# A change to a kernel

A Trainium2 kernel in raw Bass. Each change is traced through the code before it is run; then its result is given, and at the end why.

## The inputs

The reference program's inputs, by name, type and shape:

~~~text
x: float32 [2, 2048, 512]
cond_1024: float32 [2, 512]
L0_cond_Wx: float32 [512, 512]
L0_cond_Wh: float32 [512, 512]
L0_cond_b: float32 [512]
L0_ffn_w1: float32 [2048, 512]
L0_ffn_b1: float32 [2048]
L0_ffn_w2: float32 [512, 2048]
L0_ffn_b2: float32 [512]
~~~

## The kernel

This version passes the check below. Parts that the changes do not touch are left out, as marked.

~~~python
from contextlib import ExitStack
import concourse.bass as bass
from concourse import mybir
ALU = mybir.AluOpType
ACT = mybir.ActivationFunctionType
F32 = mybir.dt.float32
BF16 = mybir.dt.bfloat16
F16 = mybir.dt.float16
U16 = mybir.dt.uint16
I16 = mybir.dt.int16
I32 = mybir.dt.int32
AX_X = mybir.AxisListType.X
AX_XY = mybir.AxisListType.XY
AX_XYZ = mybir.AxisListType.XYZ
P = 128
BATCH, T, D, F = 2, 2048, 512, 2048
KT = D // P
FT = F // P
COLS = P
CHUNKS = COLS // BATCH
STEPS = T // CHUNKS
# ... lines 22 to 27 left out
WH_SCALE = 256.0
SEAM_TOL = 2.0 ** -17
GTOK = 512
NTOK = BATCH * T
GROUPS = NTOK // GTOK
# ... lines 33 to 36 left out
HALF = GTOK // 2
# ... lines 38 to 44 left out
KEPT, SPILL = 4, 3
LAST = 4
HELD = (8, 9, 10, 11)
PLACE = {0: 0, 1: 1, 2: 2, 3: 3, 5: 0, 6: 1, 7: 2}
SPILLED = (5, 6, 7)
TURNS = (1, 5, 6, 7, 3, 0, 2, LAST)
TOKENS = (5, 3, 6, 4, 7, 0, 1, 2)
def tokens(g):
    return TOKENS[g]
STORED_AT = {1: 1, 5: 0, 6: 3, 7: 0, 3: 3, 0: 0, 2: 2}
Q_SLOT = {6: 5, 7: 4, 3: 0, 0: 1, 2: 2, LAST: 6}
AHEAD = 2
assert GROUPS == KEPT + SPILL + 1
QUARTERS = 4
# ... lines 59 to 64 stand in the diff
BESIDE_FIX = {4: (0, 3), 5: (3, 6), 6: (6, 9), 7: (9, 12), 8: (12, 15), 9: (15, 18),
              10: (18, 20), 11: (20, 23), 12: (23, 26)}
def holder_of(i):
    before = [e for e in range(i) if FIRST_BANK[e] == FIRST_BANK[i]]
    return before[-1] if before else None
# ... lines 70 to 72 left out
LATE = HELD[0]
SCALED_PAIRS = (GROUPS - 1) * PAIRS + LATE // 2
EPS = 1e-8
ROUND = 1.5 * 2.0 ** 23
ACT_MAX = 255.0
# ... lines 78 to 80 left out
HQ_RING = 8
OWN = (0, 4, 8, 12)
Y_RING = KT
# ... lines 84 to 89 left out
def rnn_ffn_program(nc, xT, h0T, wx, wh, bT, w1, b1T, w2, b2T, ident, yT):
    with ExitStack() as ctx:
        def sb(name, shape, dt):
            return ctx.enter_context(nc.sbuf_tensor(name, shape, dt))
        def sem(name):
            return ctx.enter_context(nc.semaphore(name))
# ... lines 96 to 98 left out
        def part(at, words, dtype=F32):
            area = arena[:, at:at + words]
            return area if dtype == F32 else area.bitcast(dtype)
# ... lines 102 to 127 left out
        keep_words = FT * GTOK
        keep_at = xw_words + D - keep_words
        assert keep_at + KEPT * keep_words == work + keep_words
        keep_flat = part(keep_at, KEPT * keep_words)
        keep = keep_flat.rearrange("p (g f t) -> p g f t", g=KEPT, f=FT)
        rings = work + keep_words
        hidden = part(rings, HQ_RING * GTOK // 2, U16).rearrange("p (r t) -> p r t", r=HQ_RING)
        hq = part(rings, HQ_RING * GTOK // 2, F16).rearrange("p (r t) -> p r t", r=HQ_RING)
        q_second_ints = part(rings, KT * GTOK // 2, U16).rearrange("p (k t) -> p k t", k=KT)
        q_second = part(rings, KT * GTOK // 2, F16).rearrange("p (k t) -> p k t", k=KT)
        first_at = xw_words + D
        assert first_at == keep_at + STORED_AT[TURNS[0]] * keep_words
        q_first_ints = part(first_at, KT * GTOK // 2, U16).rearrange("p (k t) -> p k t", k=KT)
        q_first = part(first_at, KT * GTOK // 2, F16).rearrange("p (k t) -> p k t", k=KT)
        u_own = part(rings + HQ_RING * GTOK // 2, GTOK, I16).rearrange(
# ... lines 143 to 149 stand in the diff
        w1_words = sb("w1_words", [P, KT * F // 2], F32)
        w1t = w1_words[:, :].bitcast(F16).rearrange("p (k f) -> p k f", k=KT)
        wx_sums = w1_words[:, 0:4 * 2 * HALF].rearrange("p (i k n) -> p i k n", i=4, k=2)
        w2t = sb("w2t", [P, FT, D], F16)
        w1_ints = w2t
        x_done = x_in[:, X_ORDER[2]:X_ORDER[2] + 2]
# ... lines 156 to 161 stand in the diff
            return last_keep[:, last_at(f):last_at(f) + 2, :]
        spill = nc.dram_tensor("spill", (SPILL, P, keep_words), F32, kind="Internal").ap()
        id32 = sb("id32", [P, P], F32)
        ones = sb("ones", [1, P], F32)
        b_sb = sb("b_sb", [P, KT], F32)
# ... lines 167 to 187 left out
        s_hid_inv = sb("s_hid_inv", [P, 1], F32)
# ... lines 189 to 195 left out
        scale1 = sb("scale1", [P, FT], F32)
        bias1 = sb("bias1", [P, FT], F32)
        s2 = sb("s2", [P, KT], F32)
        s2_inv = sb("s2_inv", [P, KT], F32)
        s2_bits = sb("s2_bits", [P, KT], F32)
        bq2 = sb("bq2", [P, KT], F32)
        t2 = sb("t2", [P, KT], F32)
        bank = ctx.enter_context(nc.psum_tensor("bank", [P, 8, 512], F32))
# ... lines 204 to 273 left out
        spilled = [sem(f"spilled{n}") for n in range(QUARTERS)]
        fetched = [sem(f"fetched{n}") for n in range(QUARTERS)]
# ... lines 276 to 278 left out
        hid_spread = sem("hid_spread")
        sums_scale_ready = sem("sums_scale_ready")
        scales1_ready = sem("scales1_ready")
        scales2_ready = sem("scales2_ready")
# ... lines 283 to 293 stand in the diff
        xT_v = xT.rearrange("(k p) (g t) -> g p k t", p=P, t=GTOK)
        yT_v = yT.rearrange("(k p) (g t) -> g k p t", p=P, t=GTOK)
        xTk_v = xT.rearrange("(k p) (g t) -> g k p t", p=P, t=GTOK)
        w1_v = w1.rearrange("(i a p) d -> i p a d", a=4, p=P)
# ... lines 298 to 300 left out
        def while_flagged(engine, flag, repair, then):
            with engine.If(flag != 0):
                with engine.Fori(1, CHUNKS) as r:
# ... lines 304 to 323 left out
        block = ctx.enter_context(nc.Block())
        @block.sync
        def _(sp):
# ... lines 327 to 331 left out
            def load_x(i, par, first=False):
                if not first:
                    sp.wait_ge(x_landed[par], (i - 2) * 8 if par == 0 else (i - 1) * 8)
                nc.sync.dma_start(x_in[:, X_ORDER[i]], xT_v[X_ORDER[i]]).then_inc(x_landed[par], 16)
            def load_w(g, par, piece):
                sp.wait_ge(w_in_free, g + 1)
                nc.sync.dma_start(*piece).then_inc(w_landed[par], 16)
# ... lines 339 to 355 left out
            sp.wait_ge(product[3], GROUPS - 1)
            sp.wait_ge(w_in_free, 2 + KT)
            for n in range(FT):
                nc.sync.dma_start_transpose(w1t[:, :, n * P:(n + 1) * P],
                                            w1_ints[:, n, :]).then_inc(w1_turned, 16)
            sp.wait_ge(w1_turned, 16 * FT)
            sp.wait_ge(w_in_free, 2 + 2 * KT)
            for i in range(KT):
                nc.sync.dma_start_transpose(w2t[:, :, i * P:(i + 1) * P],
                                            w2_ints[:, i, :]).then_inc(w2_turned, 16)
            piece = keep_words // QUARTERS
            per = PAIRS // QUARTERS
            for s, g in enumerate(SPILLED):
                for n in range(QUARTERS):
                    sp.wait_ge(acc_kept, ACC_RING + TURNS.index(g) * PAIRS + (n + 1) * per)
                    if s > 0:
                        sp.wait_ge(spilled[n], 16 * s)
# ... lines 373 to 406 stand in the diff
        def _(pool):
            nc.gpsimd.dma_start(states[:, 0, :, 0:BATCH], h0T).then_inc(h0_in, 16)
            nc.gpsimd.dma_start(b1_sb[:, :], b1T).then_inc(b12_in, 16)
            nc.gpsimd.dma_start(b2_sb[:, :], b2T).then_inc(b12_in, 16)
            nc.gpsimd.memset(ones[:, :], 1.0).then_inc(ones_set, 1)
            nc.gpsimd.memset(ones_col[:, :], 1.0).then_inc(ones_set, 1)
            def x_sums(i):
# ... lines 414 to 416 left out
                elif i > 2:
# ... lines 418 to 420 left out
                done = 4 * (i - 1)
                nc.gpsimd.tensor_tensor(x_sum(i, 1), x_part(i, 0, 1), x_part(i, 0, 0),
                                        ALU.subtract).then_inc(x_sums_ready, 1)
                pool.wait_ge(x_sums_ready, done + 1)
                nc.gpsimd.tensor_tensor(x_sum(i, 3), x_part(i, 1, 1), x_part(i, 0, 1),
                                        ALU.subtract).then_inc(x_sums_ready, 1)
                nc.gpsimd.tensor_tensor(x_sum(i, 2), x_part(i, 1, 1), x_sum(i, 1),
                                        ALU.subtract).then_inc(x_sums_ready, 1)
                pool.wait_ge(x_sums_ready, done + 3)
                nc.gpsimd.tensor_tensor(x_sum(i, 4), x_part(i, 1, 0), x_sum(i, 2),
                                        ALU.subtract).then_inc(x_sums_ready, 1)
# ... lines 432 to 442 stand in the diff
            pe.sem_inc(acc_kept, ACC_RING)
            pe.sem_inc(hq_used, HQ_RING)
            pe.sem_inc(y_ready, Y_RING)
            pe.sem_inc(y_half, 1)
            def idle_products(n, at, weights, source):
                for _ in range(n):
                    nc.tensor.matmul(bank[:, at, :], weights, source, start=True, stop=True)
            pe.wait_ge(idle_set, 1)
            idle_products(IDLE_START, 7, idle_in[:, 0:P], idle_in)
            def half_product(n, at, weights, x_half, first=False):
                for k in range(2):
                    for j in range(2):
                        mm = nc.tensor.matmul(bank[:, at, j * HALF:(j + 1) * HALF],
                                              weights[:, k, j * P:(j + 1) * P], x_half[:, k, :],
                                              start=(first and j == 0 and k == 0), stop=(k == 1),
                                              skip_group_check=True)
# ... lines 459 to 470 left out
            def guess_step(s):
                n = s - (STEPS - GUESS)
                pe.wait_ge(guess_laid, n)
                for j in range(KT):
                    for k in range(KT):
                        if j == 0 and k % 2 == 0:
                            pe.wait_ge(guess_ready, 2 * (n - 1) + k // 2 + 1)
                        mm = nc.tensor.matmul(guess_bank(s, j), wh_high[:, k, j * P:(j + 1) * P],
                                              guess[:, (n - 1) % 2, k, 0:SEAM], start=False,
                                              stop=(k == KT - 1), skip_group_check=True)
                    if j % 2 == 1:
                        mm.then_inc(guess_z, 1)
            def products(n, at, state):
# ... lines 484 to 488 left out
                for j in range(KT):
                    for k in range(2, KT):
                        if j == 0:
                            pe.wait_ge(state_ready, n * KT + k + 1)
                        mm = nc.tensor.matmul(bank[:, at + j, 0:COLS],
                                              wh_sb[:, k, j * P:(j + 1) * P], state(k),
                                              start=False, stop=(k == KT - 1))
                    mm.then_inc(z_ready, 1)
# ... lines 497 to 504 left out
            def fix_step(t):
                def add(j, k):
# ... lines 507 to 517 left out
                for j, k in ((0, 2), (0, 3), (1, 2), (1, 3)):
                    mm = add(j, k)
                mm.then_inc(fixed_z, 1)
                for j, k in ((2, 1), (2, 2), (2, 3), (3, 1), (3, 2), (3, 3)):
                    mm = add(j, k)
                mm.then_inc(fixed_z, 1)
            for k in range(KT):
                pe.wait_ge(wx_in[k], 16)
                pe.wait_ge(x0_in[k], 16)
                for j in range(KT):
                    mm = nc.tensor.matmul(bank[:, j, :], wx_sb[:, k, j * P:(j + 1) * P],
                                          x_in[:, X_ORDER[0], k, :], start=(k == 0),
                                          stop=(k == KT - 1))
                    if k == KT - 1:
                        mm.then_inc(xw_acc, 1)
# ... lines 533 to 598 left out
            def turn_stat(n, at):
                pe.wait_ge(stat_ready, n + 1)
                nc.tensor.transpose(bank[0:1, at, 0:P], stat[:, :], id32[:, :]).then_inc(stat_turned, 1)
            def spread_guess():
                pe.wait_ge(row_ready, 1)
                nc.tensor.matmul(bank[:, SCALE_BANK, 0:1], ones[:, :], guess_row[:, :], start=True,
                                 stop=True).then_inc(stat_spread, 1)
            def count_seams(n, width):
                pe.wait_ge(seams_judged, n + 1)
                nc.tensor.matmul(bank[0:1, COUNT_BANK, 0:width], ones_col[:, :], seam_over[:, 0:width],
                                 start=True, stop=True).then_inc(seams_counted, 1)
            pe.wait_ge(wh_in, 16)
            pe.wait_ge(h0_in, 16)
            pe.wait_ge(small_in, 32)
            pe.wait_ge(ones_set, 2)
            pe.wait_ge(state_ready, KT)
# ... lines 615 to 621 stand in the diff
            bits.then_inc(fix_bits_set, 1)
            def first_product(f, k, states_in, at):
                return nc.tensor.matmul(bank[:, at, :], w1t[:, k, f * P:(f + 1) * P],
                                        states_in[:, k, :], start=(k == 0), stop=(k == KT - 1))
            def unchecked_product(n, made):
                i, k = n // KT, n % KT
                mm = first_product(first_tile(i), k, q_first, FIRST_BANK[i])
                if i % 2 == 1 and k == KT - 1:
                    mm.then_inc(made, 1)
# ... lines 631 to 659 left out
            def first_pair(states_in, pair, made, last=False):
                for f in (2 * pair, 2 * pair + 1):
                    for k in range(KT):
                        mm = first_product(f, k, states_in, f % 8)
                    if last and f == FT - 2:
                        mm.then_inc(half_ready, 1)
                mm.then_inc(made, 1)
            def first_products(turn, states_in, last=False):
                for pair in range(PAIRS):
                    pe.wait_ge(acc_kept, turn * PAIRS + pair + 1)
# ... lines 670 to 678 left out
            def repair(r):
                pe.wait_ge(acc_kept, ACC_RING + PAIRS)
                pe.wait_ge(seams_moved, r)
                pe.sem_inc(repair_begun, 1)
# ... lines 683 to 686 left out
                pe.sem_inc(flag_seen, 1)
            def first_again():
# ... lines 689 to 696 left out
                pe.wait_ge(kept_again, PAIRS)
# ... lines 698 to 701 left out
            for pair in range(SECOND_UNCHECKED, PAIRS):
# ... lines 703 to 706 left out
                else:
                    pe.wait_ge(acc_kept, PAIRS + pair + 1)
# ... lines 709 to 722 left out
            nc.tensor.transpose(bank[0:1, HIDDEN_BANK, 0:P], s_hid[:, :], id32[:, :]).then_inc(
# ... lines 724 to 731 left out
            def second_product(g, f, d):
                return nc.tensor.matmul(bank[:, 4 + d, :], w2t[:, f, d * P:(d + 1) * P],
                                        hq[:, f % HQ_RING, :], start=(f == 0), stop=(f == FT - 1))
            def wait_hidden(g, f):
                first = f - f % 2
                mine = sum(o < first for o in OWN)
                if first in OWN:
                    pe.wait_ge(own_ready, g * len(OWN) + mine + 1)
                else:
                    pe.wait_ge(relu_ready, g * (PAIRS - len(OWN)) + first // 2 - mine + 1)
            def opening_products(g):
                for f in range(2):
# ... lines 744 to 750 stand in the diff
                    second_product(g, f, KT - 1).then_inc(hq_used, 1)
            def last_products(g):
                for d in range(KT):
                    for f in range(FT - TOGETHER, FT):
                        if d == 0:
                            wait_hidden(g, f)
                        mm = second_product(g, f, d)
                        if d == KT - 1:
                            mm.then_inc(hq_used, 1)
                    if d < KT - 1:
                        mm.then_inc(y_acc, 1)
            def second_products(g):
                opening_products(g)
                for f in range(2, FT - TOGETHER):
                    wait_hidden(g, f)
                    for d in range(KT):
# ... lines 767 to 774 stand in the diff
            for k in range(KT):
                nc.scalar.dma_start(x_in[:, X_ORDER[0], k, :], x0_v[k]).then_inc(x0_in[k], 16)
            act.wait_ge(small_in, 32)
            def keep_direct(j):
                act.wait_ge(xw_acc, j + 1)
                first = X_ORDER[0] * SLOTS_PER_GROUP
                nc.scalar.activation(xw[:, first:first + SLOTS_PER_GROUP, j, :],
                                     bank[:, j, :].rearrange("p (s c) -> p s c", c=COLS),
                                     ACT.Identity, bias=b_sb[:, j:j + 1]).then_inc(xw_kept, 1)
            def keep_half(i, r, t, kept):
                out = xw_part(i, r, t)
                for j in range(2):
                    nc.scalar.activation(
                        out[:, :, j, :], bank[:, chain_bank(i), j * HALF:(j + 1) * HALF].rearrange(
                            "p (s c) -> p s c", c=COLS),
                        ACT.Identity, bias=b_sb[:, 2 * r + j:2 * r + j + 1]).then_inc(kept, 1)
# ... lines 791 to 809 left out
            def lay_guess(s):
# ... lines 811 to 819 left out
                src = xw[:, s].rearrange("p (a k) c -> p a k c", a=2)
                nc.scalar.activation(laid[:, :, :, 0:SEAM], src[:, :, :, 0:SEAM], ACT.Identity,
                                     scale=WH_SCALE).then_inc(guess_laid, 1)
            def guess_tanh(s):
                n = s - (STEPS - GUESS)
                for a in range(2):
                    act.wait_ge(guess_z, 2 * (n - 1) + a + 1)
                    if s < STEPS - 1:
                        nc.scalar.activation(guess[:, n % 2, 2 * a:2 * a + 2, 0:SEAM],
                                             guess_pair(s, a), ACT.Tanh,
                                             scale=1.0 / WH_SCALE).then_inc(guess_ready, 1)
                        continue
                    for j in range(2 * a, 2 * a + 2):
                        nc.scalar.activation(states[:, 0, j, BATCH:COLS], guess_pair(s, a)[:, j % 2],
                                             ACT.Tanh, scale=1.0 / WH_SCALE).then_inc(state_ready, 1)
# ... lines 835 to 889 left out
            def lay_fixed(t):
# ... lines 891 to 894 left out
                nc.scalar.activation(laid, fixed[:, t - 1].rearrange("p (a k) c -> p a k c", a=2),
                                     ACT.Identity, scale=WH_SCALE).then_inc(fixed_laid, 1)
            def fix_tanh(t):
                for a in range(2):
                    at = 4 + 2 * (t % 2) + a
                    act.wait_ge(fixed_z, 2 * (t - 1) + a + 1)
                    nc.scalar.activation(fixed[:, t - 1, 2 * a:2 * a + 2, :],
                                         bank[:, at, 0:2 * COLS].rearrange("p (k c) -> p k c", k=2),
                                         ACT.Tanh,
                                         scale=1.0 / WH_SCALE).then_inc(fixed_ready, 1)
            def keep_tile(out, f, at, cols=slice(0, GTOK)):
                return nc.scalar.activation(out[:, cols], bank[:, at, cols], ACT.Identity,
                                            bias=bq1[:, f:f + 1], scale=s1_bits[:, f:f + 1])
# ... lines 908 to 924 left out
            def first_pairs_kept(first, end):
                for pair in range(first, end):
                    act.wait_ge(acc_ready, pair + 1)
                    if first_tile(2 * pair + 1) == FIXED - 1:
                        act.wait_ge(error_ready, 2 * FIXED + 2)
                    keep_first(2 * pair).then_inc(first_kept, 1)
                    keep_first(2 * pair + 1).then_inc(acc_kept, 1)
            for t in range(1, FIXED + 1):
# ... lines 933 to 939 left out
                elif t == 8:
                    keep_first(0, slice(HALF, GTOK)).then_inc(first_kept, 1)
                elif t == 9:
                    keep_first(1, slice(0, HALF))
                elif t == 10:
                    keep_first(1, slice(HALF, GTOK)).then_inc(acc_kept, 1)
# ... lines 946 to 951 left out
            def repair(r):
# ... lines 953 to 957 left out
                act.sem_inc(flag_seen, 1)
            def kept_once_more():
                act.wait_ge(scales_again, 1)
                for pair in range(PAIRS):
                    act.wait_ge(made_again, pair + 1)
                    keep_first(2 * pair)
                    keep_first(2 * pair + 1).then_inc(kept_again, 1)
                act.wait_ge(made_again, PAIRS + SECOND_UNCHECKED)
# ... lines 966 to 972 left out
            for turn, g in enumerate(TURNS[:-1]):
# ... lines 974 to 980 left out
                if turn == 2:
                    act.wait_ge(q_ready, KT + SPILL)
                for pair in range(PAIRS):
                    act.wait_ge(acc_ready, turn * PAIRS + pair + 1)
                    if turn >= 2:
                        act.wait_ge(kept_seen, (turn - 2) * PAIRS + pair + 1)
                    if staged and pair % (PAIRS // QUARTERS) == 0:
                        act.wait_ge(spilled[pair * QUARTERS // PAIRS], (staged[-1] + 1) * 16)
                    f = 2 * pair
                    keep_pair(keep[:, at, f:f + 2, :], f)
            for pair in range(PAIRS):
                f = 2 * pair
                if f not in HELD:
                    act.wait_ge(acc_ready, (GROUPS - 1) * PAIRS + pair + 1)
                    if f > HELD[-1]:
                        act.wait_ge(acc_seen, pair - HELD[0] // 2 + 1)
# ... lines 997 to 1035 stand in the diff
                ins.then_inc(link, 1)
                dve.wait_ge(link, value)
            nc.vector.memset(idle_in, 0.0).then_inc(idle_set, 1)
            nc.vector.memset(seam_over[:, 3:4], 0.0)
            dve.sem_inc(w_in_free, 2)
            W_LINKS = 6
            def begin_integers(g, scales, inverses, absmax, first, n):
                par = g % 2
                dve.wait_ge(w_landed[par], g * 8 + (16 - 8 * par))
                src = w_in[:, par, :].rearrange("p (a d) -> p a d", a=n)
                cols = slice(first, first + n)
                linked(nc.vector.tensor_reduce(absmax[:, cols], src, AX_X, ALU.max,
# ... lines 1048 to 1052 left out
                for a in range(n):
                    last = nc.vector.tensor_scalar(src[:, a, :], src[:, a, :],
# ... lines 1055 to 1057 left out
            def end_integers(g, ints):
# ... lines 1059 to 1063 left out
                dve.sem_inc(w_in_free, 1)
# ... lines 1065 to 1069 left out
            def end(g):
# ... lines 1071 to 1080 left out
            nc.vector.tensor_tensor(wx_sums[:, 2], wx_part(0, 0), wx_part(0, 1),
                                    ALU.subtract).then_inc(wx_sums_ready, 1)
            nc.vector.tensor_tensor(wx_sums[:, 3], wx_part(1, 0), wx_sums[:, 1],
                                    ALU.subtract).then_inc(wx_sums_ready, 1)
# ... lines 1085 to 1091 left out
            def add_part(i, at, r, t, added):
                kept = xw_part(i, r, t).rearrange("p s j c -> p j s c")
                nc.vector.tensor_tensor(kept, bank[:, at, :].rearrange("p (j s c) -> p j s c", j=2,
                                                                       c=COLS),
                                        kept, ALU.add).then_inc(added, 1)
# ... lines 1097 to 1208 left out
            def check_seams(r):
                base = (r - 1) * SEAM_LINKS + 3
                done = (r + 1) * (STEPS * KT) + KT
# ... lines 1212 to 1242 left out
            def quantise(turn, ints, ready):
                states_of = group_states(TURNS[turn])
                for k in range(KT):
                    last = nc.vector.tensor_scalar(ints[:, k].rearrange("p (s c) -> p s c", c=COLS),
# ... lines 1247 to 1306 left out
            for a, slot in ((0, FIXED), (1, STEPS)):
                last = nc.vector.tensor_reduce(slot_max[:, slot:slot + 1],
# ... lines 1309 to 1322 left out
            def repair(r):
# ... lines 1324 to 1326 left out
                dve.sem_inc(repair_begun, 1)
# ... lines 1328 to 1333 left out
                dve.sem_inc(flag_seen, 1)
            def scaled_again():
# ... lines 1336 to 1339 left out
                dve.sem_inc(row_known, 1)
                dve.wait_ge(acc_ready, PAIRS + SECOND_UNCHECKED)
                dve.wait_ge(acc_kept, ACC_RING + PAIRS)
# ... lines 1343 to 1352 left out
                dve.sem_inc(scales_again, 1)
                dve.wait_ge(kept_again, PAIRS)
# ... lines 1355 to 1358 left out
            for turn, g in enumerate(TURNS):
                if turn + AHEAD < GROUPS:
                    quantise_ahead(turn + AHEAD)
                for pair in range(LATE // 2 if g == LAST else PAIRS):
                    f = first_tile(2 * pair) if turn == 0 else 2 * pair
                    dve.wait_ge(acc_kept, ACC_RING + turn * PAIRS + pair + 1)
                    source = last_pair(f) if g == LAST else keep[:, STORED_AT[g], f:f + 2, :]
# ... lines 1366 to 1368 left out
            for f, width in ((LATE, 2), (LATE + 2, 2), (LATE + 4, 2), (LATE + 6, 1), (LATE + 7, 1)):
                if f == FT - 2:
                    dve.wait_ge(half_ready, 1)
                else:
                    dve.wait_ge(acc_ready, (GROUPS - 1) * PAIRS + f // 2 + 1)
                last = nc.vector.tensor_reduce(late_max[:, f - LATE:f - LATE + width],
                                               bank[:, f % 8:f % 8 + width, :], AX_X, ALU.max)
                if f != FT - 2:
                    last.then_inc(acc_seen, 1)
            dve.wait_ge(kept_seen, SCALED_PAIRS)
            dve.wait_ge(acc_seen, PAIRS - HELD[0] // 2)
            chain(nc.vector.tensor_tensor(late_max[:, :], late_max[:, :], s1_bits[:, LATE:FT],
                                          ALU.mult))
            chain(nc.vector.tensor_tensor(hid_parts[:, SCALED_PAIRS:], late_max[:, :],
                                          bq1[:, LATE:FT], ALU.add))
            nc.vector.tensor_reduce(s_hid[:, :], hid_parts[:, :], AX_X, ALU.max).then_inc(hid_ready, 1)
            dve.wait_ge(hid_turned, 1)
            nc.vector.tensor_reduce(stat_row[:, 0:1], bank[0:1, HIDDEN_BANK, 0:P], AX_X,
                                    ALU.max).then_inc(hid_row, 1)
            dve.wait_ge(hid_spread, 1)
# ... lines 1389 to 1437 stand in the diff
            bias_steps(chain, b2_sb, s2_inv, t2)
            quantised_bias(chain, bq2, b2_sb, s2, t2)
# ... lines 1440 to 1454 stand in the diff
    from concourse.bass_utils import run_bass_kernel_spmd
    def steps_first(a):
        a = np.asarray(a).reshape(BATCH, CHUNKS, STEPS, D)
        return np.ascontiguousarray(a.transpose(3, 2, 1, 0).reshape(D, NTOK))
    def by_partition(a, tiles):
        return np.ascontiguousarray(np.asarray(a).reshape(tiles, P).T)
# ... lines 1461 to 1481 left out
~~~

## The check

Each version is built for the chip and then run in the instruction-level simulator with its race detector on. The run must end, and the outputs must be finite and agree with the reference within bounds. A version can fail by a data race, a semaphore race, a deadlock, NaN or inf, wrong values, a read of memory that it has not written, or a refusal by the build. The simulator fills memory that was never written with NaN and refuses most reads of bytes that still belong to an earlier tile.

## Change 1, to the kernel above

~~~diff
--- before.py
+++ after.py
@@ -59,6 +59,12 @@
 PAIRS = FT // 2
 LAST_TURN = GROUPS - 1
 SECOND_UNCHECKED = 2
+ORDER = (LAST, 3, 0, 5, 1, 6, 2, 7)
+BY_QUARTERS = (2, 4, 6)
+PLAIN = (0, 1, 3, 5, 7)
+HALF_F = FT // 2
+CHAIN_BANK, PLAIN_BANK, OTHER_BANK = 0, 1, 2
+TAKEN = 5
 FIRST_BANK = (0, 1, 2, 3, 0, 1, 6, 4, 5, 2, 3, 0, 1, 6, 4, 5)
 SCALE_ROW_BANK, SCALE_BANK = 0, 1
 ROW_BANK, COUNT_BANK = 7, 7
@@ -143,7 +149,28 @@
             "p (r t) -> p r t", r=2)
         last_tiles = FT - len(HELD)
         last_keep = part(0, last_tiles * GTOK).rearrange("p (f t) -> p f t", f=last_tiles)
-        xb = part(last_tiles * GTOK, KT * GTOK).rearrange("p (k t) -> p k t", k=KT)
+        xb_pair = [part(at, KT * GTOK).rearrange("p (k t) -> p k t", k=KT)
+                   for at in (last_tiles * GTOK, 0)]
+        def xb(n):
+            return xb_pair[n % 2]
+        quarter_words = keep_words // QUARTERS
+        assert KT * GTOK == quarter_words and last_tiles * GTOK == 3 * quarter_words
+        places = ([quarter_words, 2 * quarter_words]
+                  + [keep_at + 3 * keep_words + n * quarter_words for n in range(QUARTERS)]
+                  + [keep_at + n * quarter_words for n in range(QUARTERS)]
+                  + [keep_at + keep_words + n * quarter_words for n in range(2)])
+        def fetched_pair(g, f):
+            at = places[SPILLED.index(g) * QUARTERS + f // QUARTERS] + f % QUARTERS * GTOK
+            return part(at, 2 * GTOK).rearrange("p (e t) -> p e t", e=2)
+        def whole_ints(g, pair):
+            return part(keep_at + g * keep_words + pair * GTOK, GTOK, U16).rearrange(
+                "p (e t) -> p e t", e=2)
+        def whole_part(g, c, t):
+            half = part(keep_at + g * keep_words + c * HALF_F * GTOK // 2, HALF_F * GTOK // 2, F16)
+            return half.rearrange("p (f t u) -> p f t u", f=HALF_F, t=2)[:, :, t, :]
+        def whole_sum(g, m):
+            at = keep_at + g * keep_words + keep_words // 2 + (m - 1) * HALF_F * HALF // 2
+            return part(at, HALF_F * HALF // 2, F16).rearrange("p (f u) -> p f u", f=HALF_F)
         y_scaled = part((last_tiles + KT) * GTOK, GTOK)
         assert (last_tiles + KT + 1) * GTOK <= keep_at
         assert Q_SLOT[LAST] * KT * GTOK // 2 >= last_tiles * GTOK
@@ -156,6 +183,13 @@
         assert X_ORDER[3] == X_ORDER[2] + 1
         w2_ints = x_done.bitcast(F16).rearrange("p g k t -> p (g k t)").rearrange(
             "p (i f) -> p i f", i=KT)
+        w2_words = HALF_F * HALF // 2
+        assert 4 * w2_words == KT * F // 2
+        def w2_part(c, r):
+            return w2t[:, c * HALF_F:(c + 1) * HALF_F, r * HALF:(r + 1) * HALF]
+        def w2_sum(m):
+            area = w1_words[:, m * w2_words:(m + 1) * w2_words].bitcast(F16)
+            return area.rearrange("p (f n) -> p f n", f=HALF_F)
         def last_at(f):
             return f if f < HELD[0] else f - len(HELD)
         def last_pair(f):
@@ -283,11 +317,16 @@
         relu_ready = sem("relu_ready")
         own_rounded = sem("own_rounded")
         own_ready = sem("own_ready")
+        whole_made = sem("whole_made")
+        whole_sums = sem("whole_sums")
+        w2_sums = sem("w2_sums")
+        quarter_made = sem("quarter_made")
+        quarter_taken = sem("quarter_taken")
         hq_used = sem("hq_used")
         y_acc = sem("y_acc")
         y_half = sem("y_half")
         y_ready = sem("y_ready")
-        xb_landed = [sem(f"xb_landed{k}") for k in range(KT)]
+        xb_landed = [[sem(f"xb_landed{n}_{k}") for k in range(KT)] for n in range(2)]
         xb_begun = sem("xb_begun")
         xb_ready = sem("xb_ready")
         y_stored = [sem(f"y_stored{k}") for k in range(KT)]
@@ -373,34 +412,45 @@
                     at = STORED_AT[g] * keep_words + n * piece
                     nc.sync.dma_start(spill[s, :, n * piece:(n + 1) * piece],
                                       keep_flat[:, at:at + piece]).then_inc(spilled[n], 16)
-            def fetch(s, quarters):
-                sp.wait_ge(relu_ready, (s + 1) * (PAIRS - len(OWN)))
-                sp.wait_ge(own_ready, (s + 1) * len(OWN))
-                for n in quarters:
-                    sp.wait_ge(spilled[n], 16 * SPILL)
-                    if s > 0:
-                        sp.wait_ge(fetched[n], 16 * s)
-                    at = PLACE[SPILLED[s]] * keep_words + n * piece
-                    nc.sync.dma_start(keep_flat[:, at:at + piece],
-                                      spill[s, :, n * piece:(n + 1) * piece]).then_inc(fetched[n], 16)
-            def store(g):
+            def fetch(k):
+                s, n = k // QUARTERS, k % QUARTERS
+                if k < 2:
+                    sp.wait_ge(relu_ready, PAIRS - len(OWN))
+                    sp.wait_ge(own_ready, len(OWN))
+                elif k < 2 + QUARTERS:
+                    sp.wait_ge(relu_ready, 2 * (PAIRS - len(OWN)))
+                    sp.wait_ge(own_ready, 2 * len(OWN))
+                else:
+                    sp.wait_ge(quarter_made, 7 if k < 2 + 2 * QUARTERS else 14)
+                sp.wait_ge(spilled[n], 16 * SPILL)
+                if s > 0:
+                    sp.wait_ge(fetched[n], 16 * s)
+                nc.sync.dma_start(part(places[k], quarter_words),
+                                  spill[s, :, n * piece:(n + 1) * piece]).then_inc(fetched[n], 16)
+            def store(n):
                 for d in range(KT):
-                    sp.wait_ge(y_ready, Y_RING + g * KT + d + 1)
-                    nc.sync.dma_start(yT_v[tokens(g), d], xb[:, d]).then_inc(y_stored[d], 16)
-            def load_again(g):
+                    sp.wait_ge(y_ready, Y_RING + n * KT + d + 1)
+                    nc.sync.dma_start(yT_v[tokens(ORDER[n]), d], xb(n)[:, d]).then_inc(y_stored[d], 16)
+            def load_again(n):
                 for d in range(KT):
-                    sp.wait_ge(y_stored[d], g * 16)
-                    nc.sync.dma_start(xb[:, d], xTk_v[tokens(g), d]).then_inc(xb_landed[d], 16)
+                    if n > 1:
+                        sp.wait_ge(y_stored[d], (n - 1) * 16)
+                    nc.sync.dma_start(xb(n)[:, d], xTk_v[tokens(ORDER[n]), d]).then_inc(xb_landed[n % 2][d], 16)
             sp.wait_ge(acc_ready, GROUPS * PAIRS)
-            for d in range(KT):
-                nc.sync.dma_start(xb[:, d], xTk_v[tokens(0), d]).then_inc(xb_landed[d], 16)
-            for g in range(2 * SPILL):
-                store(g)
-                load_again(g + 1)
-                fetch(g // 2, (0, 1) if g % 2 == 0 else (2, 3))
-            store(GROUPS - 2)
-            load_again(GROUPS - 1)
-            store(GROUPS - 1)
+            load_again(0)
+            sp.wait_ge(relu_ready, 1)
+            sp.wait_ge(own_ready, 1)
+            load_again(1)
+            fetches = {0: (0, 1), 1: (2, 3, 4), 2: (5, 6, 7), 3: (8, 9), 4: (10, 11)}
+            for n in range(GROUPS):
+                if n == 0:
+                    for k in fetches[0]:
+                        fetch(k)
+                store(n)
+                if n + 2 < GROUPS:
+                    load_again(n + 2)
+                for k in fetches.get(n, ()) if n > 0 else ():
+                    fetch(k)
             for d in range(KT):
                 sp.wait_ge(y_stored[d], 16 * GROUPS)
         @block.gpsimd
@@ -432,11 +482,10 @@
             for i in range(1, GROUPS):
                 x_sums(i)
             pool.wait_ge(scales2_ready, 1)
-            with pool.Fori(0, GROUPS) as g:
+            for n in range(GROUPS):
                 for d in range(KT):
-                    pool.wait_ge(xb_landed[d], g * 16 + 16)
-                    pool.sem_inc(xb_begun, 1)
-                    nc.gpsimd.tensor_scalar(xb[:, d], xb[:, d], bq2[:, d:d + 1], None,
+                    pool.wait_ge(xb_landed[n % 2][d], n // 2 * 16 + 16)
+                    nc.gpsimd.tensor_scalar(xb(n)[:, d], xb(n)[:, d], bq2[:, d:d + 1], None,
                                             ALU.add).then_inc(xb_ready, 1)
         @block.tensor
         def _(pe):
@@ -615,7 +664,7 @@
             main_pass(0)
             pe.wait_ge(w2_turned, 16 * KT)
             def keep_going(n, at=IDLE_BANK):
-                idle_products(n, at, w1t[:, 0, 0:P], w1t[:, 0, 0:GTOK])
+                idle_products(n, at, w2t[:, 0, 0:P], w2t[:, 0, 0:GTOK])
             for at in range(4, 8):
                 bits = nc.tensor.matmul(bank[:, at, 0:2 * COLS], w1t[:, 0, 0:P],
                                         w1t[:, 0, 0:2 * COLS], start=True, stop=True)
@@ -744,7 +793,8 @@
                     wait_hidden(g, f)
                     for d in range(KT - 1):
                         if f == 0:
-                            pe.wait_ge(y_ready, g * KT + d + 1)
+                            if g > 0:
+                                pe.wait_ge(y_ready, Y_RING + PLAIN[g - 1] * KT + d + 1)
                         second_product(g, f, d)
                 pe.wait_ge(y_half, g + 1)
                 for f in range(2):
@@ -767,8 +817,39 @@
                         mm = second_product(g, f, d)
                     mm.then_inc(hq_used, 1)
                 last_products(g)
-            with pe.Fori(0, GROUPS) as g:
-                second_products(g)
+            def quarter_product(at, weights, hidden_quarter, first=False):
+                for f in range(HALF_F):
+                    for j in range(2):
+                        mm = nc.tensor.matmul(bank[:, at, j * HALF:(j + 1) * HALF],
+                                              weights[:, f, j * P:(j + 1) * P], hidden_quarter[:, f, :],
+                                              start=(first and f == 0 and j == 0),
+                                              stop=(f == HALF_F - 1), skip_group_check=True)
+                mm.then_inc(quarter_made, 1)
+            def products_by_quarters(i):
+                g = ORDER[BY_QUARTERS[i]]
+                pe.wait_ge(whole_made, (i + 1) * PAIRS)
+                if i > 0:
+                    pe.wait_ge(y_ready, Y_RING + (BY_QUARTERS[i - 1] + 1) * KT)
+                quarter_product(CHAIN_BANK, w2_part(0, 0), whole_part(g, 0, 0), first=True)
+                quarter_product(PLAIN_BANK, w2_part(1, 0), whole_part(g, 1, 0), first=True)
+                pe.wait_ge(w2_sums, 2)
+                pe.wait_ge(whole_sums, 4 * i + 3)
+                pe.wait_ge(quarter_taken, TAKEN * i + 1)
+                quarter_product(CHAIN_BANK, w2_sum(1), whole_sum(g, 2))
+                quarter_product(OTHER_BANK, w2_sum(0), whole_sum(g, 1), first=True)
+                pe.wait_ge(w2_sums, 4)
+                pe.wait_ge(quarter_taken, TAKEN * i + 3)
+                quarter_product(CHAIN_BANK, w2_sum(2), whole_sum(g, 3))
+                pe.wait_ge(quarter_taken, TAKEN * i + 4)
+                quarter_product(OTHER_BANK, w2_sum(3), whole_part(g, 1, 1))
+                pe.wait_ge(whole_sums, 4 * i + 4)
+                pe.wait_ge(quarter_taken, TAKEN * i + 5)
+                quarter_product(CHAIN_BANK, w2_part(1, 1), whole_sum(g, 4))
+            for n in range(GROUPS):
+                if n in BY_QUARTERS:
+                    products_by_quarters(BY_QUARTERS.index(n))
+                else:
+                    second_products(PLAIN.index(n))
         @block.scalar
         def _(act):
             x0_v = xTk_v[X_ORDER[0]]
@@ -997,39 +1078,63 @@
                     keep_pair(last_keep[:, last_at(f):last_at(f) + 2, :], f,
                               first_kept=spare_kept if f % 8 == SPARE_BANK and f > HELD[-1] else None)
             act.wait_ge(scales1_ready, 1)
-            def relus(g, source, fetches=None, first=False):
-                for f in range(0, FT, 2):
-                    if f == 4 and not first:
-                        scale_output(g - 1)
-                    if f in OWN:
-                        continue
-                    if fetches is not None:
-                        act.wait_ge(fetched[f * QUARTERS // FT], fetches * 16)
-                    act.wait_ge(hq_used, g * FT + f + 2)
-                    if source is None and f in HELD:
-                        for e in range(2):
-                            made = nc.scalar.activation(
-                                hidden[:, (f + e) % HQ_RING, :], bank[:, (f + e) % 8, :], ACT.Relu,
-                                bias=bias1[:, f + e:f + e + 1], scale=scale1[:, f + e:f + e + 1])
-                    else:
-                        src = last_pair(f) if source is None else source(f)
-                        made = nc.scalar.activation(hidden[:, f % HQ_RING:f % HQ_RING + 2, :], src,
-                                                    ACT.Relu, scale=s_hid_inv[:, 0:1])
-                    made.then_inc(relu_ready, 1)
-            def scale_output(g):
+            def hidden_source(g, f):
+                if g == LAST:
+                    return last_pair(f)
+                return fetched_pair(g, f) if g in SPILLED else keep[:, g, f:f + 2, :]
+            def ring_pair(i, f):
+                g = ORDER[PLAIN[i]]
+                if g in SPILLED:
+                    act.wait_ge(fetched[f // QUARTERS], (SPILLED.index(g) + 1) * 16)
+                act.wait_ge(hq_used, i * FT + f + 2)
+                if g == LAST and f in HELD:
+                    for e in range(2):
+                        made = nc.scalar.activation(
+                            hidden[:, (f + e) % HQ_RING, :], bank[:, (f + e) % 8, :], ACT.Relu,
+                            bias=bias1[:, f + e:f + e + 1], scale=scale1[:, f + e:f + e + 1])
+                else:
+                    made = nc.scalar.activation(hidden[:, f % HQ_RING:f % HQ_RING + 2, :],
+                                                hidden_source(g, f), ACT.Relu,
+                                                scale=s_hid_inv[:, 0:1])
+                made.then_inc(relu_ready, 1)
+            def whole_pairs(i, first, end):
+                g = ORDER[BY_QUARTERS[i]]
+                for pair in range(first, end):
+                    if pair > 0:
+                        act.wait_ge(whole_made, i * PAIRS + pair)
+                    nc.scalar.activation(whole_ints(g, pair), keep[:, g, 2 * pair:2 * pair + 2, :],
+                                         ACT.Relu, scale=s_hid_inv[:, 0:1]).then_inc(whole_made, 1)
+            def scale_output(i):
                 d = KT - 1
-                act.wait_ge(hq_used, HQ_RING + g * FT + FT)
-                act.wait_ge(y_ready, Y_RING + g * KT)
+                act.wait_ge(hq_used, HQ_RING + i * FT + FT)
+                act.wait_ge(y_ready, Y_RING + PLAIN[i] * KT)
                 nc.scalar.mul(y_scaled[:, :], bank[:, 4 + d, :],
                               s2_bits[:, d:d + 1]).then_inc(y_half, 1)
-            relus(0, lambda f: keep[:, 0, f:f + 2, :], first=True)
+            ring_pair(0, 2)
+            ring_pair(0, 6)
+            whole_pairs(0, 0, 2)
             act.wait_ge(scales2_ready, 1)
-            with act.Fori(1, LAST) as g:
-                relus(g, lambda f: keep[:, g, f:f + 2, :])
-            relus(LAST, None)
-            with act.Fori(SPILLED[0], GROUPS) as g:
-                relus(g, lambda f: keep[:, g - SPILLED[0], f:f + 2, :],
-                      fetches=g - (SPILLED[0] - 1))
+            ring_pair(0, 10)
+            whole_pairs(0, 2, 4)
+            ring_pair(0, 14)
+            whole_pairs(0, 4, 6)
+            ring_pair(1, 2)
+            scale_output(0)
+            ring_pair(1, 6)
+            whole_pairs(0, 6, 8)
+            ring_pair(1, 10)
+            ring_pair(1, 14)
+            for i in range(len(BY_QUARTERS)):
+                ring_pair(i + 2, 2)
+                scale_output(i + 1)
+                ring_pair(i + 2, 6)
+                if i + 1 < len(BY_QUARTERS):
+                    whole_pairs(i + 1, 0, 6)
+                    ring_pair(i + 2, 10)
+                    whole_pairs(i + 1, 6, 8)
+                else:
+                    ring_pair(i + 2, 10)
+                ring_pair(i + 2, 14)
         @block.vector
         def _(dve):
             def linked(ins, link, value):
@@ -1389,49 +1494,77 @@
             chain(nc.vector.tensor_scalar(s_hid[:, :], bank[:, HIDDEN_BANK, P:P + 1], EPS,
                                           1.0 / ACT_MAX, ALU.max, ALU.mult))
             linked(nc.vector.reciprocal(s_hid_inv[:, :], s_hid[:, :]), scales1_ready, 1)
-            def output(g, tiles, last=False):
+            def output(i, tiles, last=False):
+                n = PLAIN[i]
                 for d in tiles:
-                    dve.wait_ge(xb_ready, g * KT + d + 1)
+                    dve.wait_ge(xb_ready, n * KT + d + 1)
                     if d == KT - 1 and not last:
-                        dve.wait_ge(y_half, 1 + g + 1)
-                        nc.vector.tensor_tensor(xb[:, d], y_scaled[:, :], xb[:, d],
+                        dve.wait_ge(y_half, 1 + i + 1)
+                        nc.vector.tensor_tensor(xb(n)[:, d], y_scaled[:, :], xb(n)[:, d],
                                                 ALU.add).then_inc(y_ready, 1)
                         continue
                     if d < KT - 1:
-                        dve.wait_ge(y_acc, g * (KT - 1) + d + 1)
+                        dve.wait_ge(y_acc, i * (KT - 1) + d + 1)
                     else:
-                        dve.wait_ge(hq_used, HQ_RING + g * FT + FT)
+                        dve.wait_ge(hq_used, HQ_RING + i * FT + FT)
                     nc.vector.scalar_tensor_tensor(
-                        out=xb[:, d], in0=bank[:, 4 + d, :], scalar=s2_bits[:, d:d + 1],
-                        in1=xb[:, d], op0=ALU.mult, op1=ALU.add).then_inc(y_ready, 1)
-            def hidden_pair(g, f, source):
-                dve.wait_ge(hq_used, g * FT + f + 2)
+                        out=xb(n)[:, d], in0=bank[:, 4 + d, :], scalar=s2_bits[:, d:d + 1],
+                        in1=xb(n)[:, d], op0=ALU.mult, op1=ALU.add).then_inc(y_ready, 1)
+            def ring_pair(i, f):
+                g = ORDER[PLAIN[i]]
+                if g in SPILLED:
+                    dve.wait_ge(fetched[f // QUARTERS], (SPILLED.index(g) + 1) * 16)
+                if g == LAST and f in HELD:
+                    for e in range(2):
+                        nc.vector.tensor_scalar(u_own[:, e, :], bank[:, (f + e) % 8, :],
+                                                scale1[:, f + e:f + e + 1], bias1[:, f + e:f + e + 1],
+                                                ALU.mult, ALU.add).then_inc(own_rounded, 1)
+                    dve.wait_ge(own_rounded, 2)
+                    dve.wait_ge(hq_used, i * FT + f + 2)
+                    nc.vector.tensor_scalar(hidden[:, f % HQ_RING:f % HQ_RING + 2, :], u_own[:, :, :],
+                                            0.0, ACT_MAX, ALU.max, ALU.min).then_inc(own_ready, 1)
+                    return
+                dve.wait_ge(hq_used, i * FT + f + 2)
+                if g == LAST:
+                    source = last_pair(f)
+                else:
+                    source = fetched_pair(g, f) if g in SPILLED else keep[:, g, f:f + 2, :]
                 nc.vector.tensor_scalar(hidden[:, f % HQ_RING:f % HQ_RING + 2, :], source,
                                         s_hid_inv[:, :], 0.0, ALU.mult,
                                         ALU.max).then_inc(own_ready, 1)
-            def held_pair(g, f):
-                for e in range(2):
-                    nc.vector.tensor_scalar(u_own[:, e, :], bank[:, (f + e) % 8, :],
-                                            scale1[:, f + e:f + e + 1], bias1[:, f + e:f + e + 1],
-                                            ALU.mult, ALU.add).then_inc(own_rounded, 1)
-                dve.wait_ge(own_rounded, 2)
-                dve.wait_ge(hq_used, g * FT + f + 2)
-                nc.vector.tensor_scalar(hidden[:, f % HQ_RING:f % HQ_RING + 2, :], u_own[:, :, :], 0.0,
-                                        ACT_MAX, ALU.max, ALU.min).then_inc(own_ready, 1)
-            def hidden_group(g, source, fetches=None):
-                for f in OWN:
-                    if f == 4:
-                        output(g - 1, range(KT - 1))
-                    if f == 8:
-                        output(g - 1, range(KT - 1, KT))
-                    if fetches is not None:
-                        dve.wait_ge(fetched[f * QUARTERS // FT], fetches * 16)
-                    if source is None and f in HELD:
-                        held_pair(g, f)
-                    else:
-                        hidden_pair(g, f, last_pair(f) if source is None else source(f))
-            for f in OWN[:2]:
-                hidden_pair(0, f, keep[:, 0, f:f + 2, :])
+            def w2_sum_made(m, a, b, op):
+                if m in (1, 3):
+                    dve.wait_ge(w2_sums, m)
+                nc.vector.tensor_tensor(w2_sum(m), a, b, op).then_inc(w2_sums, 1)
+            def sums_of_whole(i):
+                g = ORDER[BY_QUARTERS[i]]
+                dve.wait_ge(whole_made, (i + 1) * PAIRS)
+                def difference(m, a, b):
+                    nc.vector.tensor_tensor(whole_sum(g, m), a, b, ALU.subtract).then_inc(whole_sums, 1)
+                difference(1, whole_part(g, 0, 1), whole_part(g, 0, 0))
+                difference(3, whole_part(g, 1, 1), whole_part(g, 0, 1))
+                dve.wait_ge(whole_sums, 4 * i + 1)
+                difference(2, whole_part(g, 1, 1), whole_sum(g, 1))
+                dve.wait_ge(whole_sums, 4 * i + 3)
+                difference(4, whole_part(g, 1, 0), whole_sum(g, 2))
+            def take(i, made, r, t, at, done):
+                n = BY_QUARTERS[i]
+                dve.wait_ge(quarter_made, 7 * i + made)
+                if made > 1:
+                    dve.wait_ge(quarter_taken, TAKEN * i + min(made - 1, TAKEN))
+                for j in range(2):
+                    d = 2 * r + j
+                    dve.wait_ge(xb_ready, n * KT + d + 1)
+                    block = xb(n)[:, d, t * HALF:(t + 1) * HALF]
+                    added = nc.vector.scalar_tensor_tensor(
+                        out=block, in0=bank[:, at, j * HALF:(j + 1) * HALF],
+                        scalar=s2_bits[:, d:d + 1], in1=block, op0=ALU.mult, op1=ALU.add)
+                    if done is y_ready:
+                        added.then_inc(y_ready, 1)
+                if done is quarter_taken:
+                    added.then_inc(quarter_taken, 1)
+            ring_pair(0, OWN[0])
+            ring_pair(0, OWN[1])
             chain(nc.vector.tensor_scalar(s2[:, :], w2_scale[:, :], s_hid[:, :], None, ALU.mult))
             chain(nc.vector.reciprocal(s2_inv[:, :], s2[:, :]))
             chain(nc.vector.tensor_scalar(s2_bits[:, :], s2[:, :], 1.0 / BITS_UNIT, None, ALU.mult))
@@ -1440,15 +1573,35 @@
             chain(nc.vector.tensor_scalar(scale1[:, :], s1_bits[:, :], s_hid_inv[:, :], None, ALU.mult))
             chain(nc.vector.tensor_scalar(bias1[:, :], bq1[:, :], s_hid_inv[:, :], None, ALU.mult))
             dve.sem_inc(scales2_ready, 1)
-            for f in OWN[2:]:
-                hidden_pair(0, f, keep[:, 0, f:f + 2, :])
-            with dve.Fori(1, LAST) as g:
-                hidden_group(g, lambda f: keep[:, g, f:f + 2, :])
-            hidden_group(LAST, None)
-            with dve.Fori(SPILLED[0], GROUPS) as g:
-                hidden_group(g, lambda f: keep[:, g - SPILLED[0], f:f + 2, :],
-                             fetches=g - (SPILLED[0] - 1))
-            output(GROUPS - 1, range(KT), last=True)
+            ring_pair(0, OWN[2])
+            w2_sum_made(0, w2_part(0, 1), w2_part(1, 1), ALU.add)
+            ring_pair(0, OWN[3])
+            w2_sum_made(1, w2_sum(0), w2_part(0, 0), ALU.subtract)
+            ring_pair(1, OWN[0])
+            output(0, range(KT - 1))
+            ring_pair(1, OWN[1])
+            output(0, range(KT - 1, KT))
+            ring_pair(1, OWN[2])
+            w2_sum_made(2, w2_part(0, 0), w2_part(0, 1), ALU.subtract)
+            w2_sum_made(3, w2_part(1, 0), w2_sum(1), ALU.subtract)
+            ring_pair(1, OWN[3])
+            sums_of_whole(0)
+            for i in range(len(BY_QUARTERS)):
+                output(i + 1, range(KT))
+                take(i, 1, 0, 0, CHAIN_BANK, quarter_taken)
+                take(i, 2, 0, 0, PLAIN_BANK, quarter_taken)
+                ring_pair(i + 2, OWN[0])
+                take(i, 3, 0, 1, CHAIN_BANK, quarter_taken)
+                take(i, 4, 1, 1, OTHER_BANK, quarter_taken)
+                ring_pair(i + 2, OWN[1])
+                take(i, 5, 1, 1, CHAIN_BANK, quarter_taken)
+                take(i, 6, 0, 1, OTHER_BANK, y_ready)
+                take(i, 7, 1, 0, CHAIN_BANK, y_ready)
+                ring_pair(i + 2, OWN[2])
+                if i + 1 < len(BY_QUARTERS):
+                    sums_of_whole(i + 1)
+                ring_pair(i + 2, OWN[3])
+            output(len(PLAIN) - 1, range(KT), last=True)
 def kernel(**inputs):
     import numpy as np
     import concourse.bacc as bacc
~~~

### Trace

1. The hunks, in order.
- Constants: ORDER (4,3,0,5,1,6,2,7), BY_QUARTERS, PLAIN, banks 0, 1, 2, TAKEN 5.
- Arena: two xb buffers, `places`, `fetched_pair`, and `whole_ints`, `whole_part`, `whole_sum` inside keep.
- w2: `w2_part` in w2t, `w2_sum` over w1_words.
- Semaphores: whole_made, whole_sums, w2_sums, quarter_made, quarter_taken, and eight xb_landed in place of four.
- Sync: new fetch, store and load_again.
- Pool: unrolled, xb_begun dropped.
- Tensor: keep_going on w2t, a new y_ready wait, quarter products on banks 0 to 2.
- Scalar: ring_pair, whole_pairs, scale_output.
- Vector: output, ring_pair, the sums, take, and a new order.

2. Geometry. keep_words is 16*512 = 8192 and a quarter is 2048. last_keep is words 0..6143, xb(0) 6144..8191, xb(1) 0..2047, and y_scaled starts at 8192. Group 5 is fetched to 2048, 4096 and quarters 0, 1 of keep[3]. Group 6 goes to keep[3] quarters 2, 3 and keep[0] quarters 0, 1. Group 7 goes to keep[0] quarters 2, 3 and keep[1] quarters 0, 1. No two fetches share a place.

3. Is each place free when filled? `load_again(1)` follows relu_ready 1 and own_ready 1, the pairs f=2 and f=0 of group 4, which are all of words 0..2047. k=0,1 wait for 4 and 4, so group 4 is fully read. k=2..5 wait for 8 and 8, so group 3 is read. k=6..9 wait for quarter_made 7 (group 0 finished), and k=10,11 for 14 (group 1). The later reads of keep[0] by the vector engine lie before quarter_made 7, since the seventh product waits for whole_sums 4. Each is covered.

4. In-place narrowing. Pair 0 reads words 0..1023 and writes 0..511, each element landing no later than its own source. Pair 1 reads 1024..2047 and writes 512..1023, which pair 0 read; `act.wait_ge(whole_made, i * PAIRS + pair)` orders them. Pair 7 reads 7168..8191 and writes 3584..4095. The sums at 4096..8191 start after whole_made 8(i+1). The maxima over keep finished before scales1_ready.

5. Does the algebra hold? Let A[r][c] = w2_part(c,r) and B[c][t] = whole_part(c,t). Weight sums: S1=A10+A11, S2=S1-A00, S3=A00-A10, S4=A01-S2. State sums: T1=B01-B00, T3=B11-B01, T2=B11-T1, U=B10-T2. Chain bank: A00*B00, then +S2*T2, then +S3*T3, then +A11*U. Other bank: S1*T1, then +S4*B11.
- C00 gets chain after one, plus A01*B10 from the plain bank.
- C01 gets chain after two, plus S1T1+S4B11.
- C11 gets S1T1, plus chain after three.
- C10 gets chain after four.

These are Winograd's identities with the sign of the last one folded in. take's (r,t) pairs match: (0,0), (0,0), (0,1), (1,1), (1,1), (0,1), (1,0). Differences of integers up to 255 in fp16 bits stay exact, as the values are small multiples of one unit.

6. Flags. Only f=0, j=0 has start. By the Trainium skill's PSUM page this clears the bits of the whole bank, so j=1 overwrites at its first f and both halves add afterwards. Later chain products use start=False over set bits.

7. Bank reuse. Product 3 waits for quarter_taken 1, product 5 for 3, product 6 (other bank) for 4, product 7 for 5. For the next i, `(BY_QUARTERS[i - 1] + 1) * KT` covers takes 6 and 7. In i=0, banks 0..3 held tiles 8..11; the ring products of plain 0 consumed own and relu pairs 8 and 10 before that. Banks 4..7: each plain i>0 waits for y_ready of PLAIN[i-1] and y_half i+1, the latter from scale_output(i-1).

8. w2_sum overwrites w1t. The vector engine passed acc_ready GROUPS*PAIRS for f=15, so the first products are over, and keep_going now reads w2t after w2_turned. Reads of w1t in the left-out lines cannot be seen. w2_sum(1) waits for 1 and w2_sum(3) for 3; the tensor engine waits for 2 and 4.

9. Does group 4 read last_keep too soon? Pairs 0..3 were waited for through acc_kept before scales1_ready. Pair 12 on vector waits for hq_used 14, six tiles consumed, which includes relu (0,2), issued on the scalar engine after keep_pair(14); the PSUM page gives that queue as strict FIFO. Pair 14 waits for hq_used 16, past the same point. The bank guard for 4..7 stands in left-out lines, and plain 0 needs no more of it than before.

10. Start of the pipeline. scalar ring(1,2) needs hq_used 20, twelve tiles consumed; scale_output(0) needs 24. vector: ring(1,0) at 18, output(0) d<3 by y_acc, ring(1,4), then d=3 at y_half 2. whole(0,6,8) precedes ring(1,10), so sums_of_whole(0) is fed. No cycle.

11. Trip i=0. output(1) needs y_half 3, from scale_output(1), after ring(2,2) with fetched[0] 16; k=0 was issued before store(0). Takes need xb_ready for n=2; load_again(2) follows store(0). Ring(2,8) needs fetched[2], k=2, after store(1), and output(1) is already done. Ring(2,8) needs 42, two tiles of plain 2, which ring(2,0) gives. sums_of_whole(1) needs whole_made 16; ring(2,10) on scalar needs 44, tiles 0..3, all available.

12. Trips i=1 and 2. scale_output(2) needs y_ready 16, after take 7 of n=2. Group 6 quarters 1..3 are issued after store(2), and quarter_made 7 is past. Group 7's k=8,9 come after store(3), k=10,11 after store(4) with quarter_made 14; the vector engine reaches ring(4,8) only after those. The last output waits for hq_used 8+80. load_again stops at n=7, and y_stored ends at 128.

13. xb and output counts. y_ready rises in order n: output(1), takes n=2, output(2), and so on, with four increments each. store d=0 of n=2 follows take 6 j=0, after takes 1..3 through quarter_taken 5. load_again(n) waits for y_stored (n-1)*16, the exact store of n-2. Pool thresholds 16, 32, 48, 64 per parity match. Removing xb_begun leaves no printed waiter.

14. Operands. The gpsimd touches only SBUF. take has one PSUM input and fp32 SBUF output in place. Matmuls are 128 by 128 by 256 in fp16. The net gain is nine semaphores; the total is not fully printed.

15. No fault was found. The riskiest new access is the narrowing in place and its later overwriting by fetches, closed by the whole_made wait and `quarter_made` 7 and 14. What remains uncertain is the left-out readers of w1t and the semaphore total. The forecast is a pass.

Verdict before the run: it passes the check (chance of passing: 82 in 100).

### Result

The version passed the check. It also gave the right result on a Trainium2 chip.

## Why change 1 passed

A near version failed with a semaphore race:

~~~text
SemaphoreRace: Pool (I-384) waits for semaphore $211 xb_landed0 >= 16, which can be met by SP (I-144) (incremented it to 16) and also by SP (I-150) (incremented it to 32): on hardware the wait may pass after either.
~~~

From that version to this one:

~~~diff
--- before.py
+++ after.py
@@ -327,5 +327,5 @@
         y_half = sem("y_half")
         y_ready = sem("y_ready")
-        xb_landed = [sem(f"xb_landed{k}") for k in range(KT)]
+        xb_landed = [[sem(f"xb_landed{n}_{k}") for k in range(KT)] for n in range(2)]
         xb_begun = sem("xb_begun")
         xb_ready = sem("xb_ready")
@@ -436,5 +436,5 @@
                     if n > 1:
                         sp.wait_ge(y_stored[d], (n - 1) * 16)
-                    nc.sync.dma_start(xb(n)[:, d], xTk_v[tokens(ORDER[n]), d]).then_inc(xb_landed[d], 16)
+                    nc.sync.dma_start(xb(n)[:, d], xTk_v[tokens(ORDER[n]), d]).then_inc(xb_landed[n % 2][d], 16)
             sp.wait_ge(acc_ready, GROUPS * PAIRS)
             load_again(0)
@@ -485,5 +485,5 @@
             for n in range(GROUPS):
                 for d in range(KT):
-                    pool.wait_ge(xb_landed[d], n * 16 + 16)
+                    pool.wait_ge(xb_landed[n % 2][d], n // 2 * 16 + 16)
                     nc.gpsimd.tensor_scalar(xb(n)[:, d], xb(n)[:, d], bq2[:, d:d + 1], None,
                                             ALU.add).then_inc(xb_ready, 1)
~~~

The easiest place to break was the prefetch of x into two buffers. `load_again(0)` and `load_again(1)` are both issued before any store. Between them stand only `sp.wait_ge(relu_ready, 1)` and `sp.wait_ge(own_ready, 1)`, which say nothing about whether load 0 has landed or Pool has passed its wait for it.

In the near version both loads of tile d incremented one `xb_landed[d]`. Pool's wait for 16 could therefore be met by load 0 (to 16) or by load 1 (to 32). The message names exactly that pair of SP instructions for `xb_landed0`. The rule, that a wait must not be satisfiable by different unordered increments, comes from the message. The DMA page agrees: two DMAs in flight on one semaphore can fill each other's count, so each in-flight slot needs its own.

Here `xb_landed[n % 2][d]` keeps loads 0 and 1 apart. On one semaphore the next load is n+2, and `sp.wait_ge(y_stored[d], (n - 1) * 16)`, taken for that load, asks for (n+1)*16, so store n has landed. Store n waits for `y_ready`, which follows `xb_ready` and so Pool's wait for load n. The thresholds `n // 2 * 16 + 16` are 16, 32, 48, 64 for each parity, each met by a single load.

The trace in hindsight. The forecast was right. Step 13 came nearest: it gave "16, 32, 48, 64 per parity match" and the `y_stored` wait of `load_again(n)`. It checked counts and buffer reuse, but did not ask whether load 0 and load 1 could meet one Pool wait. It also did not follow store n back through `xb_ready` to that wait. Step 15 named the narrowing in place as the riskiest access, not this one. Step 8 left unseen readers of `w1t` open, step 9 the guard of banks 4 to 7, and step 14 the semaphore total. The pass in the simulator shows the build accepts the total and no race was reported; the right result on the chip is consistent with the other two.

To carry over. When a change prefetches into a second buffer, list which loads can be in flight together and give each its own semaphore. Then check that the next load on the same semaphore is held until the previous one has landed or the consumer has passed its wait for it.
